# A change to a kernel

A Trainium2 kernel in Tile. Each change is traced through the code before it is run; then its result is given, and at the end why.

## The inputs

From the reference program:

~~~python
kernel_name = 'mk_xattn_ffn_d2_seqx_r8_87b434'
~~~

The reference program's inputs, by name, type and shape:

~~~text
x: float32 [32, 64, 512]
ctx_4096: float32 [32, 64, 512]
L0_xattn_Wq: float32 [512, 4096]
L0_xattn_bq: float32 [4096]
L0_xattn_Wkv: float32 [512, 2048]
L0_xattn_bkv: float32 [2048]
L0_xattn_Wo: float32 [4096, 512]
L0_xattn_bo: float32 [512]
L0_ffn_gate_w: float32 [512, 8]
L0_ffn_up_w: float32 [512, 1024]
L0_ffn_down_w: float32 [1024, 512]
L0_ffn_fc1_w: float32 [512, 256]
L0_ffn_fc2_w: float32 [256, 512]
L0_ffn_expert_w: float32 [256, 256]
L0_ffn_ln_gamma: float32 [512]
L0_ffn_ln_beta: float32 [512]
L1_xattn_wq: float32 [512, 512]
L1_xattn_wk: float32 [128, 512]
L1_xattn_wv: float32 [128, 512]
L1_xattn_wo: float32 [512, 512]
L1_xattn_ln_w: float32 [512]
L1_ffn_W_gate: float32 [512, 8]
L1_ffn_b_gate: float32 [8]
L1_ffn_W_e: float32 [8, 512, 512]
L1_ffn_b_e: float32 [8, 512]
~~~

## The kernel

This version passes the check below. Parts that the changes do not touch are left out, as marked.

~~~python
import math
from contextlib import ExitStack
import concourse.bass as bass
import concourse.tile as tile
from concourse import mybir
from concourse.masks import make_identity
from concourse._compat import with_exitstack
F32 = mybir.dt.float32
I32 = mybir.dt.int32
AF = mybir.ActivationFunctionType
ALU = mybir.AluOpType
AX = mybir.AxisListType
PSUM = bass.MemoryType.PSUM
P = 128
T = 2048
HID = 512
KT = HID // P
CH = 512
NC = T // CH
TT = CH // P
NG = 8
NE = 8
EPS = 1e-5
@with_exitstack
def layers(ctx: ExitStack, tc: tile.TileContext, a: dict, out: bass.AP):
    nc = tc.nc
    nc.scalar.preload_act_table_set("natural_log_exp_and_others")
    const = ctx.enter_context(tc.tile_pool(name="const", bufs=1))
    xpool = ctx.enter_context(tc.tile_pool(name="xres", bufs=1))
    small = ctx.enter_context(tc.tile_pool(name="small", bufs=4))
    banks = ExitStack()
    pools = {"psum": banks.enter_context(tc.tile_pool(name="psum", bufs=2, space=PSUM))}
    dram = ctx.enter_context(tc.tile_pool(name="dram", bufs=1, space=bass.MemoryType.DRAM))
    room = ExitStack()
    pools["work"] = room.enter_context(tc.tile_pool(name="work0", bufs=2))
    bufs = {"t8": 2, "t4": 2, "t2": 4}
    arena = xpool.tile([P, NE, KT, HID], F32, tag="arena", name="arena")
    cells = arena.rearrange("p e k n -> p (e k n)")
    def quarters(at, n):
        return cells[:, at : at + n * 512].rearrange("p (i k n) -> p i k n", k=2, n=256)
# ... lines 41 to 53 left out
    def t8(name):
        return pools["work"].tile([P, 4, 512], F32, tag="t8", name=name, bufs=bufs["t8"])
    def t4(name):
        return pools["work"].tile([P, 2, 512], F32, tag="t4", name=name, bufs=bufs["t4"])
    def t2(name):
        return pools["work"].tile([P, 512], F32, tag="t2", name=name, bufs=bufs["t2"])
    def ps_mm(name):
        return pools["psum"].tile(
            [P, 512], F32, tag="mm", name=name, bufs=pools.get("mm", 4)
        )
    def ps_sc(name):
        return pools["psum"].tile([P, 512], F32, tag="sc", name=name, bufs=2)
    def ps_sc2(name):
        return pools["psum"].tile([P, 2, 512], F32, tag="sc2", name=name, bufs=2)
    def ps_tr(name):
        return pools["psum"].tile([P, 512], F32, tag="tr", name=name, bufs=2)
    def accumulate(ps, pairs):
        for i, (lhsT, rhs) in enumerate(pairs):
            nc.tensor.matmul(ps, lhsT, rhs, start=(i == 0), stop=(i == len(pairs) - 1))
    def pin(ins):
        return tc.keep_in_program_order(ins)
    def accumulate_next(ps, pairs):
        for i, (lhsT, rhs) in enumerate(pairs):
            pin(
                nc.tensor.matmul(ps, lhsT, rhs, start=(i == 0), stop=(i == len(pairs) - 1))
            )
    weights = xpool.tile([P, 2, 5120], F32, tag="weights", name="weights")
    def rows(ap):
        return ap.rearrange("(k p) n -> p k n", p=P)
    def part(w, at, k, n):
        return w[:, at : at + k * n].rearrange("p (k n) -> p k n", k=k)
    def load_queries0(g, slot):
        wq = part(weights[:, slot], 0, KT, 512)
        nc.sync.dma_start(wq, rows(a["Wq"][:, g * 512 : (g + 1) * 512]))
        return wq
    def load_out0(g, slot):
        wo = part(weights[:, slot], 3072, 4, HID)
        nc.sync.dma_start(wo, rows(a["Wo"][g * 512 : (g + 1) * 512, :]))
        return wo
    def load_attn0(g, slot):
        return load_queries0(g, slot), load_out0(g, slot)
    def load_kv(g, value):
        w = part(weights[:, value], 2048, KT, 2 * P)
        at = (value * NG + g) * P
        nc.sync.dma_start(w, rows(a["Wkv"][:, at : at + 2 * P]))
        return w
    def load_up():
        w = weights[:, 0]
        up, latent = part(w, 0, KT, 1024), part(w, 4096, KT, 256)
        nc.sync.dma_start(up, rows(a["up_w"]))
        return up, latent
    def fold_latent(dst):
        fc1 = t4("fc1").rearrange("p a (b n) -> p (a b) n", n=256)
        nc.sync.dma_start(fc1, rows(a["fc1_w"]))
# ... lines 108 to 124 left out
    def load_down():
        w = weights[:, 1]
        down, fc2 = part(w, 0, 8, HID), part(w, 4096, 2, HID)
        nc.sync.dma_start(down, rows(a["down_w"]))
        nc.sync.dma_start(fc2, rows(a["fc2_w"]))
        return down, fc2
    def load_attn1():
        w = weights.rearrange("p i n -> p (i n)")
        kT = [w[:, i : i + CH] for i in (0, 512, 1024, 5632)]
        vb = [part(w, i, 8, P) for i in (1536, 2560, 3584, 4608)]
        wq, wo = part(w, 6144, KT, HID), part(w, 8192, 4, HID)
        wkv = t4("w_kv")
        wk, wv = (wkv[:, i, :].rearrange("p (k n) -> p k n", k=KT) for i in range(2))
        nc.sync.dma_start(wk, rows(a["wk1"]))
        nc.sync.dma_start(wv, rows(a["wv1"]))
        nc.sync.dma_start(wq, rows(a["wq1"]))
        nc.sync.dma_start(wo, rows(a["wo1"]))
        return wq, wk, wv, wo, kT, vb
    def load_experts(es):
        for e in es:
            nc.sync.dma_start(arena[:, e], rows(a["W_e"][e]))
    X = xpool.tile([P, NC * TT, HID], F32, tag="x", name="x")
    xs = [X[:, i, :] for i in range(NC * TT)]
    def load_ctx(c, dst):
        src = rows(a["ctxT"][:, c * CH : (c + 1) * CH])
        if len(dst.shape) == 4:
            for j in range(2):
                for i in range(2):
                    nc.sync.dma_start(
                        dst[:, 2 * j + i], src[:, 2 * j : 2 * j + 2, i * 256 : (i + 1) * 256]
                    )
        else:
            nc.sync.dma_start(dst, src)
# ... lines 158 to 168 left out
    def constant(name, shape, src):
        t = const.tile(shape, F32, tag=name, name=name)
        nc.gpsimd.dma_start(t, src)
        return t
    def gate_columns(name, src):
        t = const.tile([P, KT, 32], F32, tag=name, name=name)
        nc.gpsimd.memset(t, 0.0)
        nc.gpsimd.dma_start(t[:, :, 0:NE], rows(src))
        return t
    ident = const.tile([P, P], F32, tag="ident", name="ident")
    make_identity(nc, ident)
    bq = constant("bq", [P, 32], a["bqT"])
    bkv = constant("bkv", [P, 16], a["bkvT"])
    bo = constant("bo", [P, HID], a["bo"].broadcast_to([P, HID]))
    gate0 = gate_columns("gate0", a["gate_w"])
    ln_w = constant("ln_w", [P, KT], a["ln_wT"])
    gate1 = gate_columns("gate1", a["W_gate"])
    b_gate = constant("b_gate", [P, NE], a["b_gate"].broadcast_to([P, NE]))
    head_mask = const.tile([P, NG], F32, tag="head_mask", name="head_mask")
    nc.gpsimd.memset(head_mask, 1.0)
    nc.gpsimd.affine_select(
        out=head_mask, in_=head_mask, compare_op=ALU.is_ge, fill=0.0,
        base=0, pattern=[[-16, NG]], channel_multiplier=1,
    )
    nc.gpsimd.affine_select(
        out=head_mask, in_=head_mask, compare_op=ALU.is_ge, fill=0.0,
        base=15, pattern=[[16, NG]], channel_multiplier=-1,
    )
    odd_mask = const.tile([P, 2], F32, tag="odd_mask", name="odd_mask")
    nc.vector.tensor_reduce(
        odd_mask, head_mask.rearrange("p (i r) -> p r i", r=2), AX.X, ALU.add
    )
    pair_mask = const.tile([P, 32], F32, tag="pair_mask", name="pair_mask")
# ... lines 202 to 204 left out
    earlier = const.tile([P, NE, NE], F32, tag="earlier", name="earlier")
    nc.gpsimd.memset(earlier, 1.0)
    nc.gpsimd.affine_select(
        out=earlier, in_=earlier, compare_op=ALU.is_gt, fill=0.0,
        base=0, pattern=[[1, NE], [-1, NE]], channel_multiplier=0,
    )
    before = const.tile([P, P], F32, tag="before", name="before")
    nc.gpsimd.memset(before, 1.0)
    nc.gpsimd.affine_select(
        out=before, in_=before, compare_op=ALU.is_gt, fill=0.0,
        base=0, pattern=[[1, P]], channel_multiplier=-1,
    )
    ones = const.tile([P, P], F32, tag="ones", name="ones")
    nc.gpsimd.memset(ones, 1.0)
    steps = const.tile([P, 64], F32, tag="steps", name="steps")
    nc.gpsimd.iota(
        steps, pattern=[[1, 64]], base=0, channel_multiplier=0,
        allow_small_or_imprecise_dtypes=True,
    )
    FIRST = (NC - 1) * CH
    FULL = -(-(2 * FIRST - NE * (P - 1)) // P)
    COVER = (2 * FIRST + NE * (P - 1)) // P
    NB = (2 * T + NE * (P - 1)) // P
    xg = dram.tile([NE * T, HID], F32, name="xg")
    yg = dram.tile([NB * P, HID], F32, name="yg")
    start_row = const.tile([P, NE], F32, tag="start_row", name="start_row")
    nc.gpsimd.iota(
        start_row, pattern=[[T, NE]], base=0, channel_multiplier=0,
        allow_small_or_imprecise_dtypes=True,
    )
    zero = const.tile([P, P], F32, tag="zero", name="zero")
# ... lines 236 to 238 left out
    def clear_list(e):
        ins = nc.sync.dma_start(
            xg[e * T : (e + 1) * T, :].rearrange("(p m) (k n) -> p (m k) n", p=P, n=P),
            zero[:, None, :].broadcast_to([P, T // P * KT, P]),
        )
        clearings.append(ins.ins)
# ... lines 245 to 258 left out
    def gate_sums(parts, ps, name):
        for t in range(TT):
            s = slice(t * P, (t + 1) * P)
            pin(nc.tensor.transpose(ps[:, s], parts[:, s], ident))
        logits = small.tile([P, TT, NE], F32, tag="lg", name=f"lgs_{name}")
        pin(
            nc.vector.tensor_reduce(
                logits, ps.rearrange("p (t k e) -> p t e k", t=TT, k=KT)[:, :, 0:NE, :],
                AX.X, ALU.add,
            )
        )
        return logits
    def inv_sqrt(v, name):
        y = small.tile(v.shape, F32, tag="rsqrt", name=f"rs_{name}")
        nc.vector.tensor_scalar(
            y.bitcast(I32), v.bitcast(I32), -0.5, float(0x5F3759DF), ALU.mult, ALU.add
        )
        half = small.tile(v.shape, F32, tag="half", name=f"hf_{name}")
        nc.vector.tensor_scalar(half, v, -0.5, None, ALU.mult)
        u = small.tile(v.shape, F32, tag="newton", name=f"nw_{name}")
        for _ in range(3):
# ... lines 280 to 283 left out
    def first_inv_sqrt(v, name):
        y = small.tile(v.shape, F32, tag="rsqrt", name=f"rs_{name}")
        nc.scalar.activation(y, v, AF.Ln)
        nc.scalar.activation(y, y, AF.Exp, scale=-0.5)
        half = small.tile(v.shape, F32, tag="half", name=f"hf_{name}")
        nc.vector.tensor_scalar(half, v, -0.5, None, ALU.mult)
        u = small.tile(v.shape, F32, tag="newton", name=f"nw_{name}")
        nc.vector.tensor_tensor(u, y, y, ALU.mult)
        nc.vector.tensor_tensor(u, u, half, ALU.mult)
        nc.vector.scalar_tensor_tensor(y, u, 1.5, y, ALU.add, ALU.mult)
        return y
    def row_stats(tiles, name, rms=False, root=inv_sqrt, pinned=False):
        mv = small.tile([P, len(tiles), 2], F32, tag="mv", name=f"mv_{name}")
        for t, x in enumerate(tiles):
            st = small.tile([P, 6], F32, tag="bnst", name=f"st_{name}_{t}")
# ... lines 299 to 302 left out
        v = small.tile([P, len(tiles)], F32, tag="var", name=f"v_{name}")
# ... lines 304 to 310 left out
    def softmax(dst, ps, scale, name):
        d3 = dst.rearrange("p (g m) -> p g m", g=8)
        p3 = ps.rearrange("p (g m) -> p g m", g=8)
        mx = small.tile([P, 8], F32, tag="mx", name=f"mx_{name}")
        nc.vector.tensor_reduce(mx, p3, AX.X, ALU.max)
        nc.vector.tensor_tensor(d3, p3, mx[:, :, None].broadcast_to([P, 8, 64]), ALU.subtract)
        nc.scalar.activation(dst, dst, AF.Exp, scale=scale)
        sm = small.tile([P, 8], F32, tag="sm", name=f"sm_{name}")
        nc.vector.tensor_reduce(sm, d3, AX.X, ALU.add)
        rs = small.tile([P, 8], F32, tag="rs", name=f"rs_{name}")
        nc.vector.reciprocal(rs, sm)
        nc.vector.tensor_tensor(d3, d3, rs[:, :, None].broadcast_to([P, 8, 64]), ALU.mult)
    def chunk_stats(c, name, **how):
        return row_stats(xs[c * TT : (c + 1) * TT], name, **how)
    def q_heads(qT, h):
        v = qT.rearrange("p a (b n) -> p (a b) n", n=P)
        return v[:, (h // 2) * 8 : (h // 2) * 8 + 8, (h % 2) * 64 : (h % 2) * 64 + 64]
    def q_pair(qT, p, b):
        return qT.rearrange("p a (b n) -> p (a b) n", n=P)[:, p * 8 + b, :]
    def add_to_x(i, ps):
        nc.vector.tensor_tensor(xs[i], ps, xs[i], ALU.add)
    def left_sums(engine, a11, a12, a21, a22, sums):
        s1, s2, s4 = sums if isinstance(sums, list) else (sums[:, i] for i in range(3))
        engine.tensor_tensor(s1, a21, a22, ALU.add)
        engine.tensor_tensor(s2, s1, a11, ALU.subtract)
        engine.tensor_tensor(a21, a11, a21, ALU.subtract)
        engine.tensor_tensor(s4, a12, s2, ALU.subtract)
        return {"11": a11, "12": a12, "22": a22, "1": s1, "2": s2, "3": a21, "4": s4}
    def right_sums(engine, b11, b12, b21, b22, sums, t3=None):
        t1, t2, t4 = (sums[:, i] for i in range(3))
        t3 = b12 if t3 is None else t3
        engine.tensor_tensor(t1, b12, b11, ALU.subtract)
        engine.tensor_tensor(t2, b22, t1, ALU.subtract)
        engine.tensor_tensor(t3, b22, b12, ALU.subtract)
        engine.tensor_tensor(t4, b21, t2, ALU.subtract)
        return {"11": b11, "21": b21, "22": b22, "1": t1, "2": t2, "3": t3, "4": t4}
# ... lines 347 to 359 left out
    def w_quarters(w):
        return [w[:, 2 * i : 2 * i + 2, j * 256 : (j + 1) * 256] for i in range(2) for j in range(2)]
    class InOrder:
        def __init__(self, engine):
            self.engine = engine
        def tensor_tensor(self, *operands):
            pin(self.engine.tensor_tensor(*operands))
    adder = [InOrder(nc.gpsimd)]
    def add_bias(c):
        for x in xs[c * TT : (c + 1) * TT]:
            adder[0].tensor_tensor(x, x, bo, ALU.add)
# ... lines 371 to 398 left out
    def attn0_right(hx, engine):
        return right_sums(engine, hx[:, 0], hx[:, 1], hx[:, 2], hx[:, 3], hx[:, 4:7])
    kv_room = pools["work"].tile([P, 2, 2048], F32, tag="kv_room", name="kv_room", bufs=1)
# ... lines 402 to 409 left out
    kv_tiles = pools["work"].tile([P, 5, 512], F32, tag="kv", name="kv", bufs=1)
    kv_free, kv = list(range(5)), {}
    def kv_left(w, value):
        k11, k12, k21, k22 = (
            w[:, 2 * j : 2 * j + 2, i * P : (i + 1) * P] for i in range(2) for j in range(2)
        )
        return left_sums(adder[0], k11, k12, k21, k22, kv_sums[value])
    def ctx_right(c):
        x = ctx_q[c % 2]
        return right_sums(adder[0], x[:, 0], x[:, 1], x[:, 2], x[:, 3], ctx_sums[c % 2])
# ... lines 420 to 424 left out
        dst = [kv_tiles[:, kv[value, g + i, c], :] for i in range(2)]
# ... lines 426 to 440 left out
        def keep(ps, i, at):
            u = kept[at // 2][:, at % 2 * 256 : at % 2 * 256 + 256]
            if value:
                nc.scalar.copy(u, ps[:, 0:256])
            else:
                nc.scalar.activation(
                    u, ps[:, 0:256], AF.Identity, bias=bkv[:, g + i : g + i + 1]
                )
            return u
        def close(i, half, ps, u):
            ordered.tensor_tensor(
                dst[i][:, half * 256 : half * 256 + 256], ps[:, 0:256], u, ALU.add
            )
# ... lines 454 to 488 left out
    def kv_use(value, g, c):
        at = kv.pop((value, g, c))
        kv_free.append(at)
        return kv_tiles[:, at, :]
# ... lines 493 to 498 left out
        def with_bias(ps, heads, name):
            u = t2(f"{name}_{n}")
            for m in range(2):
                nc.scalar.activation(
                    u[:, m * 256 : (m + 1) * 256], ps[:, m * 256 : (m + 1) * 256], AF.Identity,
                    bias=bq[:, 4 * g + 2 * heads + m : 4 * g + 2 * heads + m + 1],
                )
            return u
        def close(heads, half, ps, u):
            pin(
                nc.vector.tensor_tensor(
                    q5[:, heads, :, 4 * half : 4 * half + 4, :],
                    ps.rearrange("p (m b q) -> p m b q", m=2, q=64),
                    u.rearrange("p (m b q) -> p m b q", m=2, q=64),
                    ALU.add,
                )
            )
# ... lines 516 to 540 left out
    def attn0_scores(g, c, qT):
        n = f"a{g}_{c}"
        kT = kv_use(0, g, c)
        at = t4(f"at_{n}")
        for p in range(2):
            sc = ps_sc(f"sc_{n}_{p}")
            for b in range(8):
                s = slice(b * 64, (b + 1) * 64)
                accumulate_next(sc[:, s], [(q_pair(qT, p, b), kT[:, s])])
            softmax(at[:, p, :], sc, 1.0 / math.sqrt(128), f"{n}_{p}")
        return at
    def attn0_turn(g, c, at):
        n = f"o{g}_{c}"
        atT = t4(f"atT_{n}").rearrange("p a (b q) -> p (a b) q", q=2 * P)
        atT = atT.rearrange("p t (i q) -> p t i q", i=2)
        for p in range(2):
            pt = ps_mm(f"pt_{n}_{p}").rearrange("p (t n) -> p t n", t=TT)
            for t in range(TT):
                pin(
                    nc.tensor.transpose(pt[:, t, :], at[:, p, t * P : (t + 1) * P], ident)
                )
            nc.scalar.copy(atT[:, :, p, :], pt)
        return atT
# ... lines 564 to 585 left out
        def add(tokens, half, ps):
            i = c * TT + 2 * tokens
            dst = X[:, i : i + 2, half * 256 : (half + 1) * 256]
            nc.vector.tensor_tensor(dst, ps.rearrange("p (m n) -> p m n", m=2), dst, ALU.add)
# ... lines 590 to 615 left out
    def open_visit(v):
        w = w_next
        k11, k12, k21, k22 = w_quarters(w[0])
        visits[v] = {"w": w, "q": left_sums(adder[0], k11, k21, k12, k22, wq_sums)}
    def kv_chunk(p, j):
        return 2 * (2 * p // NG) + j, 2 * p % NG
    def make_kv(value, p, j):
        c, g = kv_chunk(p, j)
        attn0_kv(value, g, c, kv_lefts[value], ctx_rights[c])
# ... lines 625 to 634 left out
    NP = NC // 2 * NG // 2
# ... lines 636 to 649 left out
        for _ in range(3):
            next(q, None)
        for _ in range(2):
# ... lines 653 to 660 left out
        for _ in range(3):
# ... lines 662 to 717 left out
    pools["work"] = ctx.enter_context(tc.tile_pool(name="work", bufs=2))
# ... lines 719 to 746 left out
    def ffn_route(c, parts):
        n = f"f{c}"
        logits = gate_sums(parts, ps_sc(f"lg_{n}"), n)
        top = small.tile([P, TT, NE], F32, tag="top", name=f"top_{n}")
        for t in range(TT):
            nc.vector.max(top[:, t, :], logits[:, t, :])
        rw = small.tile([P, TT], F32, tag="rw", name=f"rw_{n}")
        nc.vector.tensor_tensor(rw, top[:, :, 0], top[:, :, 1], ALU.add)
        return rw
# ... lines 756 to 768 left out
    def ffn_up(c, right):
        hs = [t8(f"hs_f{c}_{j}").rearrange("p i (k n) -> p i k n", k=2) for j in range(2)]
        def half(j):
            n, left = f"f{c}_{j}", ups[j]
            def keep(ps, name):
                u = t2(f"{name}_{n}")
                nc.scalar.copy(u, ps)
                return u
            def close(block, ps, u):
                h = hs[j][:, block].rearrange("p k n -> p (k n)")
                nc.vector.tensor_tensor(h, ps, u, ALU.add)
                nc.scalar.activation(h, h, AF.Relu)
                nc.gpsimd.tensor_tensor(h, h, h, ALU.mult)
# ... lines 782 to 807 left out
        for _ in range(7):
# ... lines 809 to 821 left out
        def both(left, right):
            return [(lefts[j][left], downs[j][right]) for j in range(2)]
        def add(tokens, half, ps):
            dst = s8[:, 2 * tokens : 2 * tokens + 2, half * 256 : (half + 1) * 256]
            nc.vector.tensor_tensor(dst, ps.rearrange("p (m n) -> p m n", m=2), dst, ALU.add)
# ... lines 827 to 873 left out
    pools["psum"] = banks.enter_context(tc.tile_pool(name="psum1", bufs=2, space=PSUM))
# ... lines 875 to 903 left out
    def norm_row(c, t, stats, h, i=None):
        mv, rstd = stats
        i = t if i is None else i
        pin(
            nc.vector.tensor_scalar(
                h, xs[c * TT + t], mv[:, i, 0:1], rstd[:, i : i + 1], ALU.subtract, ALU.mult
            )
        )
    def turn_row(t, h, res, name):
        pt = ps_tr(f"pt_{name}_{t}").rearrange("p (k n) -> p k n", k=KT)
        for k in range(KT):
            pin(
                nc.tensor.transpose(pt[:, k, :], h[:, k * P : (k + 1) * P], ident)
            )
        nc.scalar.copy(res[:, :, t * P : (t + 1) * P], pt)
    def attn1_mask(c, b):
        i = (c * 8 + b) % 4
        kb = key_slots[:, i * P : (i + 1) * P]
        pin(
            nc.gpsimd.tensor_tensor(
                kb.rearrange("p (r m) -> p r m", r=2),
                kT1[c][:, None, b * 64 : (b + 1) * 64].broadcast_to([P, 2, 64]),
                odd_mask[:, :, None].broadcast_to([P, 2, 64]),
                ALU.mult,
            )
        )
        return kb
    def attn1_scores(c, b, qT, kb):
# ... lines 932 to 940 left out
        for u in range(2):
            s4 = sc[u][:, :, 0:256].rearrange("p i (g m) -> p i g m", m=64)
            a4 = at[:, 2 * u : 2 * u + 2, :].rearrange("p i (g m) -> p i g m", m=64)
            mx = small.tile([P, 2, 4], F32, tag="mx", name=f"mx_{n}_{u}")
# ... lines 945 to 994 left out
    def attn1_out(k, oT, halves):
        for i in halves:
            pp = shared.pop() if shared else ps_mm(f"pp_{k}_{i}")[:, 0:256]
            ss = slice(256 * i, 256 * i + 256)
            accumulate_next(pp, [(oT[:, j, :], wo1[:, j, ss]) for j in range(4)])
            x = xs[k][:, ss]
            nc.vector.tensor_tensor(x, pp, x, ALU.add)
    def attn1_queries(c, rT, qT, j, halves):
        for i in halves:
            pq = ps_mm(f"pq_b{c}_{j}_{i}")
            shared[:] = [pq[:, 256:512]]
            pq = pq[:, 0:256]
            ss = slice(256 * i, 256 * i + 256)
            accumulate_next(
                pq, [(wq1[:, k, j * P : (j + 1) * P], rT[:, k, ss]) for k in range(KT)]
            )
            nc.scalar.copy(
                q_heads(qT, j)[:, 4 * i : 4 * i + 4], pq.rearrange("p (b q) -> p b q", q=64)
            )
    counts, slots = [], {}
    def route_parts(c, fT):
        n = f"e{c}"
        return gate_parts(gate1, lambda k: fT[:, k, :], ps_tr(f"gp_{n}"), n)
    def route_keep(c, parts):
# ... lines 1019 to 1025 left out
        rank = small.tile([P, TT, NE], F32, tag="rank", name=f"rank_{n}", bufs=2)
# ... lines 1027 to 1029 left out
        tmp = t2(f"cmp_{n}").rearrange("p (i t e f) -> p i t e f", i=2, t=TT, e=NE)
# ... lines 1031 to 1040 left out
        keep = small.tile([P, TT, NE], F32, tag="keep", name=f"keep_{n}")
        pin(nc.vector.tensor_scalar(keep, rank, 1.5, None, ALU.is_lt))
        return keep
    def route_places(c, keep):
# ... lines 1045 to 1049 left out
        tot = small.tile([P, 2, TT, NE], F32, tag="tot", name=f"tot_{n}", bufs=2)
        pin(nc.vector.tensor_copy(tot, cnt[:, 0:64].rearrange("p (i t e) -> p i t e", i=2, t=TT)))
        run = small.tile([P, TT + 1, NE], F32, tag="run", name=f"run_{n}", bufs=2)
        if counts:
            pin(nc.vector.tensor_copy(run[:, 0, :], counts[-1]))
        else:
            pin(nc.vector.memset(run[:, 0, :], 0.0))
        for t in range(TT):
            pin(nc.vector.tensor_tensor(run[:, t + 1, :], run[:, t, :], tot[:, 1, t, :], ALU.add))
        counts.append(run[:, TT, :])
        pos = small.tile([P, TT, NE], F32, tag="pos", name=f"pos_{n}")
        pin(nc.vector.tensor_tensor(pos, tot[:, 0], run[:, 0:TT, :], ALU.add))
        slots[c] = (pos, keep)
        return chosen(pos, keep, start_row, n)
    scatters, full_loads = {c: [] for c in range(NC)}, []
    def route_row(c, h, at, t, r):
# ... lines 1066 to 1075 left out
        if c == NC - 1:
            for load in full_loads:
                tc.declare_no_dep(ins, load, reason="rows of full blocks are others")
        for clearing in clearings:
            tc.add_manual_dep(ins, clearing.name, waits, reason="cleared before")
        scatters[c].append(ins)
    def chosen(pos, keep, offset, name):
        q = small.tile([P, TT, NE], F32, tag="q", name=f"q_{name}", bufs=2)
        if len(offset.shape) == 2:
            offset = offset[:, None, :].broadcast_to([P, TT, NE])
        pin(nc.vector.tensor_tensor(q, pos, offset, ALU.add))
        pin(nc.vector.tensor_tensor(q, q, keep, ALU.mult))
        two = small.tile([P, 2, TT], F32, tag="two", name=f"two_{name}", bufs=2)
        pin(nc.vector.tensor_reduce(two[:, 1, :], q, AX.X, ALU.max))
        pin(nc.vector.tensor_reduce(two[:, 0, :], q, AX.X, ALU.add))
        pin(nc.vector.tensor_tensor(two[:, 0, :], two[:, 0, :], two[:, 1, :], ALU.subtract))
        at = small.tile([P, 2, TT], I32, tag=f"at_{name}", name=f"at_{name}", bufs=1)
        pin(nc.vector.tensor_copy(at, two))
        return at
    def whole_blocks(dst, count, op, name):
        cmp = t2(f"cmp_{name}")[:, 0 : NE * 16].rearrange("p (e t) -> p e t", e=NE)
        first = 1 if op == ALU.is_ge else 0
        scaled = small.tile([P, NE], F32, tag="scaled", name=f"sc_{name}", bufs=2)
        pin(nc.vector.tensor_scalar(scaled, count, 1.0 / P, None, ALU.mult))
        pin(
            nc.vector.tensor_tensor(
                cmp, scaled[:, :, None].broadcast_to([P, NE, 16]),
                steps[:, None, first : first + 16].broadcast_to([P, NE, 16]), op,
            )
        )
        pin(nc.vector.tensor_reduce(dst, cmp, AX.X, ALU.add))
    num = const.tile([P, 3, NE], F32, tag="num", name="num")
    slot = const.tile([P, 3, NE], F32, tag="slot", name="slot")
    block = const.tile([P, 3, NE], F32, tag="block", name="block")
    shift = const.tile([P, 3, NE], F32, tag="shift", name="shift")
    def lay_class(k, before, name):
        tmp = t2(f"lay_{name}")[:, 0 : NE * NE].rearrange("p (e f) -> p e f", e=NE)
        pin(
            nc.vector.tensor_tensor(
                tmp, num[:, k, None, :].broadcast_to([P, NE, NE]), earlier, ALU.mult
            )
        )
        pin(nc.vector.tensor_reduce(slot[:, k, :], tmp, AX.X, ALU.add))
        if before is not None:
            pin(nc.vector.tensor_scalar(slot[:, k, :], slot[:, k, :], before, None, ALU.add))
        pin(nc.vector.tensor_tensor(shift[:, k, :], slot[:, k, :], block[:, k, :], ALU.subtract))
        pin(nc.vector.tensor_scalar(shift[:, k, :], shift[:, k, :], float(P), None, ALU.mult))
    def class_slots(j0, j1, classes, name):
        nb, ns = j1 - j0, classes * NE - 1
        flat = [x[0:1].rearrange("p k e -> p (k e)") for x in (num, slot, block)]
        tmp = t4(f"own_{name}").rearrange("p a n -> p (a n)")
        own = tmp[0:1, 0 : nb * ns].rearrange("p (j s) -> p j s", s=ns)
        ends = small.tile([1, 3, 3 * NE], F32, tag="ends", name=f"ends_{name}", bufs=1)[:, :, 0:ns]
        pin(nc.vector.tensor_tensor(ends[:, 0], flat[1][:, 0:ns], flat[0][:, 0:ns], ALU.add))
        pin(nc.vector.memset(ends[:, 1], 1.0))
        for k in range(1, classes):
            pin(nc.vector.memset(ends[:, 1, k * NE - 1 : k * NE], 1.0 - NE))
        pin(
            nc.vector.tensor_tensor(
                ends[:, 2], flat[2][:, 1 : ns + 1], flat[2][:, 0:ns], ALU.subtract
            )
        )
        pin(nc.vector.tensor_tensor(ends[:, 2], ends[:, 2], flat[0][:, 0:ns], ALU.subtract))
        at = small.tile([1, 2, 24], F32, tag="blk", name=f"blk_{name}", bufs=1)[:, :, 0:nb]
        for i in range(2):
            pin(
                nc.vector.tensor_tensor(
                    own,
                    ends[:, 0, None, :].broadcast_to([1, nb, ns]),
                    steps[0:1, j0:j1, None].broadcast_to([1, nb, ns]),
                    ALU.is_le,
                )
            )
            pin(
                nc.vector.tensor_tensor(
                    own, own, ends[:, 1 + i, None, :].broadcast_to([1, nb, ns]), ALU.mult
                )
            )
            pin(nc.vector.tensor_reduce(at[:, i, :], own, AX.X, ALU.add))
        e, b = at[:, 0, :], at[:, 1, :]
        pin(nc.vector.tensor_tensor(b, b, steps[0:1, j0:j1], ALU.add))
        pin(nc.vector.tensor_scalar(b, b, float(T // P - 1), float(P), ALU.min, ALU.mult))
        pin(nc.vector.scalar_tensor_tensor(b, e, float(T), b, ALU.mult, ALU.add))
        bi = small.tile([1, 2, 24], I32, tag="bi", name=f"bi_{name}", bufs=2)[:, :, 0:nb]
        pin(nc.vector.tensor_copy(bi, at))
        return bi
    def close_full():
        pin(nc.vector.memset(block[:, 0, :], 0.0))
        whole_blocks(num[:, 0, :], counts[NC - 2], ALU.is_ge, "full")
        lay_class(0, None, "0")
        yield
        whole_blocks(block[:, 2, :], counts[NC - 2], ALU.is_gt, "cover")
        pin(nc.vector.tensor_copy(block[:, 1, :], num[:, 0, :]))
        pin(nc.vector.tensor_tensor(num[:, 1, :], block[:, 2, :], num[:, 0, :], ALU.subtract))
        yield
        yield class_slots(0, FULL, 1, "full")
    def close_rest():
        whole_blocks(num[:, 2, :], counts[NC - 1], ALU.is_gt, "all")
        pin(nc.vector.tensor_tensor(num[:, 2, :], num[:, 2, :], block[:, 2, :], ALU.subtract))
        total = small.tile([P, 2], F32, tag="total", name="total", bufs=1)
        pin(nc.vector.tensor_reduce(total[:, 0:1], num[:, 0, :], AX.X, ALU.add))
        pin(nc.vector.tensor_reduce(total[:, 1:2], block[:, 2, :], AX.X, ALU.add))
        lay_class(1, total[:, 0:1], "1")
        lay_class(2, total[:, 1:2], "2")
        return class_slots(FULL, NB, 3, "rest")
    def token_rows(c):
        pos, keep = slots[c]
        k = 0 if c < NC - 1 else 1
        n = f"r{c}"
        wide = [P, TT, NE]
        edge = small.tile([P, 2, NE], F32, tag="edge", name=f"edge_{n}", bufs=2)
        pin(nc.vector.tensor_scalar(edge[:, 0, :], block[:, k + 1, :], float(P), None, ALU.mult))
        pin(nc.vector.tensor_tensor(edge[:, 1, :], shift[:, k, :], shift[:, k + 1, :], ALU.subtract))
        off = small.tile([P, TT, NE], F32, tag="off", name=f"off_{n}", bufs=2)
        pin(nc.vector.tensor_tensor(off, pos, edge[:, 0, None, :].broadcast_to(wide), ALU.is_lt))
        pin(nc.vector.tensor_tensor(off, off, edge[:, 1, None, :].broadcast_to(wide), ALU.mult))
        pin(
            nc.vector.tensor_tensor(
                off, off, shift[:, k + 1, None, :].broadcast_to(wide), ALU.add
            )
        )
        return chosen(pos, keep, off, n)
    def load_rows(j0, j1):
        base = 0 if j0 < FULL else FULL
        xr = t8(f"xr_{j0}")
        for j in range(j0, j1):
            v = nc.values_load(
                tables[base][0:1, 1, j - base : j - base + 1], engines=[mybir.EngineType.SP],
                min_val=0, max_val=NE * T - P,
                skip_runtime_bounds_check_because="an expert's list and a block within it",
            )
            load = nc.sync.dma_start(xr[:, j - j0, :], xg[bass.ds(v, P), :]).ins
            for c in range(NC):
                for ins in scatters[c]:
                    if j < FULL and c == NC - 1:
                        tc.declare_no_dep(load, ins, reason="rows of full blocks are others")
                    else:
                        tc.add_manual_dep(load, ins.name, waits, reason="all rows are written")
            if j < FULL:
                full_loads.append(load)
        return xr
    def block_turn(j, xr):
        pt = ps_tr(f"px_{j}").rearrange("p (k n) -> p k n", k=KT)
        for k in range(KT):
            pin(nc.tensor.transpose(pt[:, k, :], xr[:, k * P : (k + 1) * P], ident))
        xT = t2(f"xT_{j}").rearrange("p (k n) -> p k n", k=KT)
        nc.scalar.copy(xT, pt)
        return xT
    def block_expert(j, xT):
        base = 0 if j < FULL else FULL
        v = [
            nc.values_load(
                tables[base][0:1, 0, j - base : j - base + 1], engines=[e],
                min_val=0, max_val=NE - 1,
                skip_runtime_bounds_check_because="a count of lists, less than NE",
            )
            for e in (mybir.EngineType.PE, mybir.EngineType.DVE)
        ]
        py = ps_mm(f"py_{j}")
# ... lines 1235 to 1237 left out
        )
        y = t2(f"y_{j}")
        pin(nc.vector.tensor_tensor(y, py, be1[:, bass.ds(v[1], 1), :], ALU.add))
        nc.scalar.activation(y, y, AF.Relu, scale=0.5)
        nc.scalar.dma_start(yg[j * P : (j + 1) * P, :], y)
    def gather(c, t, at, ys):
        slots_of = COVER if c < NC - 1 else NB
        for r in range(2):
            nc.gpsimd.indirect_dma_start(
                out=ys[:, r, :],
                out_offset=None,
                in_=yg[0 : slots_of * P, :],
                in_offset=bass.IndirectOffsetOnAxis(ap=at[:, r, t : t + 1], axis=0),
            )
    def combine(c, t, ys):
        x = xs[c * TT + t]
        pin(nc.vector.tensor_tensor(ys[:, 0, :], ys[:, 0, :], ys[:, 1, :], ALU.add))
        pin(nc.vector.tensor_tensor(x, x, ys[:, 0, :], ALU.add))
        nc.sync.dma_start(out[(c * TT + t) * P : (c * TT + t + 1) * P, :], x)
# ... lines 1257 to 1259 left out
    def rows_step(c, t0):
        n = f"b{c}"
        if t0 == 0:
            prep["rT", c] = t8(f"rT_{n}")
        prep["hb", c, t0] = [t2(f"h_{n}_{t}") for t in (t0, t0 + 1)]
        for i in range(2):
            norm_row(c, t0 + i, prep["stats", c], prep["hb", c, t0][i])
    def turn_step(c, t0):
        for i in range(2):
            turn_row(t0 + i, prep["hb", c, t0][i], prep["rT", c], f"b{c}")
    def route_step(c, step):
        n = f"e{c}"
        if step in ("rows0", "rows2"):
            t0 = int(step[-1])
            if t0 == 0:
                prep["h"] = route_rows if c < NC - 2 else t8(f"h_{n}")
            stats = row_stats(
                [xs[c * TT + t0 + i] for i in range(2)], f"{n}_{t0}", root=first_inv_sqrt
            )
            for i in range(2):
                norm_row(c, t0 + i, stats, prep["h"][:, t0 + i, :], i)
        elif step in ("turn0", "turn2"):
            t0 = int(step[-1])
            if t0 == 0:
                prep["fT"] = route_T if c < NC - 2 else t8(f"fT_{n}")
            for t in (t0, t0 + 1):
                turn_row(t, prep["h"][:, t, :], prep["fT"], n)
        elif step == "logits":
            prep["parts"] = route_parts(c, prep["fT"])
        elif step == "ranks":
            prep["keep"] = route_keep(c, prep["parts"])
        elif step == "places":
            at = route_places(c, prep["keep"])
            sends.extend((c, prep["h"], at, t, r) for t in range(TT) for r in range(2))
    sends, tables, kb, ats = [], {}, {}, {}
    vs = [attn1_keys(0)]
    prep["rT", 0] = t8("rT_b0")
    for t in range(TT):
        turn_row(t, rows_b0[t], prep["rT", 0], "b0")
# ... lines 1299 to 1316 left out
    ROUTE = {
        0: ["rows0"], 1: ["turn0"], 3: ["rows2"], 4: ["turn2"], 5: ["logits"], 6: ["places"]
    }
    ROUTE_LAST = {0: ["rows0"], 1: ["turn0"], 2: ["turn2"], 3: ["logits"]}
    mixes = {}
    def mix_slot(k):
        if k % 4 == 0 and k // 4 == NC - 1:
            last = t8("mix_last")
            mixes.update({k + i: last[:, i, :] for i in range(4)})
        return mixes.get(k, mix_slots[k % 4]).rearrange("p (j q) -> p j q", j=4)
    oTs = {}
    NI = 8 * NC
    for i in range(NI + 1):
# ... lines 1330 to 1332 left out
        if i < NI:
            ats[i] = attn1_scores(c, b, prep["qT", c], kb.pop(i))
        if i in (1, 3):
            attn1_blocks((i + 3) // 2, *vs[(i + 3) // 2])
        if i > 0:
            atT = attn1_turn(*divmod(i - 1, 8), ats.pop(i - 1))
        if c + 1 < NC:
            if b == 0:
                prep["qT", c + 1] = t8(f"qT_b{c + 1}")
            attn1_queries(c + 1, prep["rT", c + 1], prep["qT", c + 1], b // 2, (b % 2,))
        if 0 < c < NC:
            for step in (ROUTE if c + 1 < NC else ROUTE_LAST).get(b, ()):
                route_step(c - 1, step)
        if c + 2 < NC:
            if b == 4:
                prep["stats", c + 2] = chunk_stats(c + 2, f"b{c + 2}", rms=True)
            elif b == 5:
                rows_step(c + 2, 0)
            elif b == 6:
                turn_step(c + 2, 0)
                rows_step(c + 2, 2)
            elif b == 7:
                turn_step(c + 2, 2)
        if c == NC - 1 and b == 1:
            for e in range(NE):
                nc.sync.dma_start(
                    be1[:, e, :], a["b_e"][e : e + 1, :].broadcast_to([P, HID])
                )
        if i > 0:
# ... lines 1362 to 1364 left out
        if i > 2:
            k = (i - 3) // 2
            if c == NC - 1 and b > 0 or c == NC:
                if i % 2 == 1:
                    attn1_out(k, oTs.pop(k), (0, 1))
            else:
                attn1_out(k, oTs[k], (1 - i % 2,))
        if 0 < c < NC and b == (5 if c + 1 < NC else 3):
            route_step(c - 1, "ranks")
        elif c == NC - 1 and b == 4:
            route_step(c - 1, "places")
        if c == NC - 1 and b == 1:
            route_step(c - 1, "rows2")
        if c == NC - 1 and b == 5:
            closing = close_full()
        if c == NC - 1 and b >= 5:
            tables[0] = next(closing)
        if c == NC - 1 and b == 7:
            route_step(NC - 1, "rows0")
        for _ in range(2 if c + 1 < NC else 3):
            if sends:
                route_row(*sends.pop(0))
        if c == NC - 1 and b == 1:
            load_experts(range(5, NE))
    assert not sends
    xr, turned, waiting, back = {}, None, [], 0
    def send_back(c, t):
        nonlocal back
        ys = weights[:, 1, back % 5 * 1024 : (back % 5 + 1) * 1024]
        back += 1
        ys = ys.rearrange("p (r n) -> p r n", r=2)
        gather(c, t, slots[c], ys)
        waiting.append((c, t, ys))
    between = {
        2: ["rows2"], 5: ["turn2"], 6: ["logits"], 7: ["ranks"],
        8: ["places"],
    }
    left = [(c, t) for c in range(NC - 1) for t in range(TT)]
    loads = [(j, min(j + 4, FULL)) for j in range(0, FULL, 4)]
    loads += [(j, min(j + 4, NB)) for j in range(FULL, NB, 4)]
    for m in range(NB + 1):
        xT = turned
        if m < NB:
            if loads and loads[0][0] == m:
                j0, j1 = loads.pop(0)
                rows_m = load_rows(j0, j1)
                xr.update({j: rows_m[:, j - j0, :] for j in range(j0, j1)})
            if m == 0:
                route_step(NC - 1, "turn0")
            turned = block_turn(m, xr.pop(m))
        if m > 0:
            block_expert(m - 1, xT)
        if m == 1:
            attn1_out(NC * TT - 1, oTs.pop(NC * TT - 1), (0, 1))
        for step in between.get(m, ()):
            route_step(NC - 1, step)
        for _ in range(2):
            if sends:
                route_row(*sends.pop(0))
        if m == 9:
            tables[FULL] = close_rest()
        elif m > 16 and m - 17 < NC:
            slots[m - 17] = token_rows(m - 17)
        if m >= COVER and left:
            for _ in range(2 - m % 2):
                if left:
                    send_back(*left.pop(0))
        for _ in range(2 - m % 2 if COVER + 2 <= m < NB else 0):
            combine(*waiting.pop(0))
    assert not sends and not left
    for t in range(TT):
        send_back(NC - 1, t)
        combine(*waiting.pop(0))
    while waiting:
        combine(*waiting.pop(0))
def kernel(
    x, ctx_4096, L0_xattn_Wq, L0_xattn_bq, L0_xattn_Wkv, L0_xattn_bkv, L0_xattn_Wo,
# ... lines 1442 to 1444 left out
):
# ... lines 1446 to 1477 left out
    for name, v in laid.items():
        v = np.ascontiguousarray(v)
        arrays[f"in_{name}"] = v
        aps[name] = nc.dram_tensor(
            f"in_{name}", v.shape, mybir.dt.from_np(v.dtype), kind="ExternalInput"
        ).ap()
    out = nc.dram_tensor("out_0", (T, HID), F32, kind="ExternalOutput").ap()
# ... lines 1485 to 1489 left out
~~~

## The check

Each version is built for the chip and then run in the instruction-level simulator with its race detector on. The run must end, and the outputs must be finite and agree with the reference within bounds. A version can fail by a data race, a semaphore race, a deadlock, NaN or inf, wrong values, a read of memory that it has not written, or a refusal by the build. The simulator fills memory that was never written with NaN and refuses most reads of bytes that still belong to an earlier tile. Tile gives a tile its slot at its first write; tiles of one tag take their slots in the order in which the code first writes them, while other ready work may be reordered; a deadlock over slots is found when the kernel is built.

## Change 1, to the kernel above

~~~diff
--- before.py
+++ after.py
@@ -224,6 +224,7 @@
     FIRST = (NC - 1) * CH
     FULL = -(-(2 * FIRST - NE * (P - 1)) // P)
     COVER = (2 * FIRST + NE * (P - 1)) // P
+    EARLY = max((2 * (NC - 2) * CH + NE * (P - 1)) // P, FULL + NE)
     NB = (2 * T + NE * (P - 1)) // P
     xg = dram.tile([NE * T, HID], F32, name="xg")
     yg = dram.tile([NB * P, HID], F32, name="yg")
@@ -1104,28 +1105,43 @@
             )
         )
         pin(nc.vector.tensor_reduce(dst, cmp, AX.X, ALU.add))
-    num = const.tile([P, 3, NE], F32, tag="num", name="num")
-    slot = const.tile([P, 3, NE], F32, tag="slot", name="slot")
-    block = const.tile([P, 3, NE], F32, tag="block", name="block")
-    shift = const.tile([P, 3, NE], F32, tag="shift", name="shift")
-    def lay_class(k, before, name):
+    num = const.tile([P, 6, NE], F32, tag="num", name="num")
+    slot = const.tile([P, 6, NE], F32, tag="slot", name="slot")
+    block = const.tile([P, 6, NE], F32, tag="block", name="block")
+    shift = const.tile([P, 6, NE], F32, tag="shift", name="shift")
+    begun = const.tile([P, 2, NE], F32, tag="begun", name="begun")
+    full = const.tile([P, NE], F32, tag="full", name="full")
+    late = const.tile([P, 3, NE], F32, tag="late", name="late")
+    ends_at = const.tile([P, 6], F32, tag="ends_at", name="ends_at")
+    def sums_before(dst, count, name):
         tmp = t2(f"lay_{name}")[:, 0 : NE * NE].rearrange("p (e f) -> p e f", e=NE)
         pin(
             nc.vector.tensor_tensor(
-                tmp, num[:, k, None, :].broadcast_to([P, NE, NE]), earlier, ALU.mult
-            )
-        )
-        pin(nc.vector.tensor_reduce(slot[:, k, :], tmp, AX.X, ALU.add))
-        if before is not None:
-            pin(nc.vector.tensor_scalar(slot[:, k, :], slot[:, k, :], before, None, ALU.add))
+                tmp, count[:, None, :].broadcast_to([P, NE, NE]), earlier, ALU.mult
+            )
+        )
+        pin(nc.vector.tensor_reduce(dst, tmp, AX.X, ALU.add))
+    def lay_class(k, name):
+        sums_before(slot[:, k, :], num[:, k, :], name)
+        if k > 0:
+            pin(
+                nc.vector.tensor_scalar(
+                    slot[:, k, :], slot[:, k, :], ends_at[:, k - 1 : k], None, ALU.add
+                )
+            )
+        pin(
+            nc.vector.tensor_tensor(
+                ends_at[:, k : k + 1], slot[:, k, NE - 1 : NE], num[:, k, NE - 1 : NE], ALU.add
+            )
+        )
         pin(nc.vector.tensor_tensor(shift[:, k, :], slot[:, k, :], block[:, k, :], ALU.subtract))
         pin(nc.vector.tensor_scalar(shift[:, k, :], shift[:, k, :], float(P), None, ALU.mult))
     def class_slots(j0, j1, classes, name):
         nb, ns = j1 - j0, classes * NE - 1
         flat = [x[0:1].rearrange("p k e -> p (k e)") for x in (num, slot, block)]
-        tmp = t4(f"own_{name}").rearrange("p a n -> p (a n)")
+        tmp = t8(f"own_{name}").rearrange("p a n -> p (a n)")
         own = tmp[0:1, 0 : nb * ns].rearrange("p (j s) -> p j s", s=ns)
-        ends = small.tile([1, 3, 3 * NE], F32, tag="ends", name=f"ends_{name}", bufs=1)[:, :, 0:ns]
+        ends = small.tile([1, 3, 6 * NE], F32, tag="ends", name=f"ends_{name}", bufs=1)[:, :, 0:ns]
         pin(nc.vector.tensor_tensor(ends[:, 0], flat[1][:, 0:ns], flat[0][:, 0:ns], ALU.add))
         pin(nc.vector.memset(ends[:, 1], 1.0))
         for k in range(1, classes):
@@ -1160,40 +1176,74 @@
         pin(nc.vector.tensor_copy(bi, at))
         return bi
     def close_full():
-        pin(nc.vector.memset(block[:, 0, :], 0.0))
-        whole_blocks(num[:, 0, :], counts[NC - 2], ALU.is_ge, "full")
-        lay_class(0, None, "0")
+        v = nc.vector
+        whole_blocks(full, counts[NC - 2], ALU.is_ge, "full")
+        pin(v.tensor_tensor(num[:, 0, :], begun[:, 0, :], full, ALU.min))
+        lay_class(0, "0")
         yield
-        whole_blocks(block[:, 2, :], counts[NC - 2], ALU.is_gt, "cover")
-        pin(nc.vector.tensor_copy(block[:, 1, :], num[:, 0, :]))
-        pin(nc.vector.tensor_tensor(num[:, 1, :], block[:, 2, :], num[:, 0, :], ALU.subtract))
+        c, behind = late[:, 0, :], late[:, 1, :]
+        pin(v.tensor_tensor(c, full, num[:, 0, :], ALU.subtract))
+        sums_before(behind, c, "c")
+        pin(v.tensor_scalar(behind, behind, ends_at[:, 0:1], -1.0, ALU.add, ALU.mult))
+        pin(v.tensor_scalar(behind, behind, float(FULL), 0.0, ALU.add, ALU.max))
+        pin(v.tensor_tensor(num[:, 1, :], behind, c, ALU.min))
+        pin(v.memset(block[:, 0, :], 0.0))
+        pin(v.tensor_copy(block[:, 1, :], num[:, 0, :]))
+        lay_class(1, "1")
         yield
-        yield class_slots(0, FULL, 1, "full")
+        yield class_slots(0, FULL, 2, "full")
     def close_rest():
-        whole_blocks(num[:, 2, :], counts[NC - 1], ALU.is_gt, "all")
-        pin(nc.vector.tensor_tensor(num[:, 2, :], num[:, 2, :], block[:, 2, :], ALU.subtract))
-        total = small.tile([P, 2], F32, tag="total", name="total", bufs=1)
-        pin(nc.vector.tensor_reduce(total[:, 0:1], num[:, 0, :], AX.X, ALU.add))
-        pin(nc.vector.tensor_reduce(total[:, 1:2], block[:, 2, :], AX.X, ALU.add))
-        lay_class(1, total[:, 0:1], "1")
-        lay_class(2, total[:, 1:2], "2")
-        return class_slots(FULL, NB, 3, "rest")
+        v = nc.vector
+        whole_blocks(begun[:, 1, :], counts[NC - 2], ALU.is_gt, "cover")
+        pin(v.tensor_tensor(num[:, 2, :], begun[:, 0, :], num[:, 0, :], ALU.subtract))
+        pin(v.tensor_tensor(num[:, 3, :], late[:, 0, :], num[:, 1, :], ALU.subtract))
+        pin(v.tensor_tensor(num[:, 4, :], begun[:, 1, :], full, ALU.subtract))
+        pin(v.tensor_tensor(num[:, 4, :], num[:, 4, :], num[:, 2, :], ALU.subtract))
+        whole_blocks(num[:, 5, :], counts[NC - 1], ALU.is_gt, "all")
+        pin(v.tensor_tensor(num[:, 5, :], num[:, 5, :], begun[:, 1, :], ALU.subtract))
+        pin(v.tensor_copy(block[:, 2, :], full))
+        pin(v.tensor_tensor(block[:, 3, :], num[:, 0, :], num[:, 1, :], ALU.add))
+        pin(v.tensor_copy(block[:, 4, :], full))
+        pin(v.tensor_copy(block[:, 5, :], begun[:, 1, :]))
+        for k in range(2, 6):
+            lay_class(k, str(k))
+        pin(v.tensor_tensor(late[:, 1, :], shift[:, 2, :], shift[:, 4, :], ALU.subtract))
+        pin(v.tensor_tensor(late[:, 1, :], late[:, 1, :], num[:, 2, :], ALU.mult))
+        pin(v.tensor_tensor(late[:, 2, :], late[:, 1, :], shift[:, 4, :], ALU.add))
+        return class_slots(FULL, NB, 6, "rest")
     def token_rows(c):
         pos, keep = slots[c]
-        k = 0 if c < NC - 1 else 1
         n = f"r{c}"
         wide = [P, TT, NE]
-        edge = small.tile([P, 2, NE], F32, tag="edge", name=f"edge_{n}", bufs=2)
-        pin(nc.vector.tensor_scalar(edge[:, 0, :], block[:, k + 1, :], float(P), None, ALU.mult))
-        pin(nc.vector.tensor_tensor(edge[:, 1, :], shift[:, k, :], shift[:, k + 1, :], ALU.subtract))
+        if c < NC - 2:
+            top, below = shift[:, 2, :], [(block[:, 2, :], shift[:, 0, :])]
+        elif c == NC - 2:
+            top, below = late[:, 2, :], [
+                (block[:, 2, :], shift[:, 3, :]),
+                (block[:, 3, :], shift[:, 1, :]),
+                (block[:, 1, :], shift[:, 0, :]),
+            ]
+        else:
+            top, below = shift[:, 5, :], [(block[:, 5, :], late[:, 2, :])]
         off = small.tile([P, TT, NE], F32, tag="off", name=f"off_{n}", bufs=2)
-        pin(nc.vector.tensor_tensor(off, pos, edge[:, 0, None, :].broadcast_to(wide), ALU.is_lt))
-        pin(nc.vector.tensor_tensor(off, off, edge[:, 1, None, :].broadcast_to(wide), ALU.mult))
-        pin(
-            nc.vector.tensor_tensor(
-                off, off, shift[:, k + 1, None, :].broadcast_to(wide), ALU.add
-            )
-        )
+        low = small.tile([P, TT, NE], F32, tag="low", name=f"low_{n}", bufs=2)
+        pin(nc.vector.tensor_copy(off, top[:, None, :].broadcast_to(wide)))
+        for i, (edge_block, own_shift) in enumerate(below):
+            edge = small.tile([P, 2, NE], F32, tag="edge", name=f"edge_{n}_{i}", bufs=2)
+            pin(nc.vector.tensor_scalar(edge[:, 0, :], edge_block, float(P), None, ALU.mult))
+            pin(nc.vector.tensor_tensor(edge[:, 1, :], own_shift, top, ALU.subtract))
+            pin(
+                nc.vector.tensor_tensor(
+                    low, pos, edge[:, 0, None, :].broadcast_to(wide), ALU.is_lt
+                )
+            )
+            pin(
+                nc.vector.tensor_tensor(
+                    low, low, edge[:, 1, None, :].broadcast_to(wide), ALU.mult
+                )
+            )
+            pin(nc.vector.tensor_tensor(off, off, low, ALU.add))
+            top = own_shift
         return chosen(pos, keep, off, n)
     def load_rows(j0, j1):
         base = 0 if j0 < FULL else FULL
@@ -1241,7 +1291,7 @@
         nc.scalar.activation(y, y, AF.Relu, scale=0.5)
         nc.scalar.dma_start(yg[j * P : (j + 1) * P, :], y)
     def gather(c, t, at, ys):
-        slots_of = COVER if c < NC - 1 else NB
+        slots_of = EARLY if c < NC - 2 else COVER if c < NC - 1 else NB
         for r in range(2):
             nc.gpsimd.indirect_dma_start(
                 out=ys[:, r, :],
@@ -1375,6 +1425,8 @@
             route_step(c - 1, "places")
         if c == NC - 1 and b == 1:
             route_step(c - 1, "rows2")
+        if c == NC - 2 and b == 7:
+            whole_blocks(begun[:, 0, :], counts[NC - 3], ALU.is_gt, "early")
         if c == NC - 1 and b == 5:
             closing = close_full()
         if c == NC - 1 and b >= 5:
@@ -1425,11 +1477,10 @@
             tables[FULL] = close_rest()
         elif m > 16 and m - 17 < NC:
             slots[m - 17] = token_rows(m - 17)
-        if m >= COVER and left:
-            for _ in range(2 - m % 2):
-                if left:
-                    send_back(*left.pop(0))
-        for _ in range(2 - m % 2 if COVER + 2 <= m < NB else 0):
+        if m >= EARLY and left:
+            assert m >= COVER or left[0][0] < NC - 2
+            send_back(*left.pop(0))
+        if m >= EARLY + 2 and waiting:
             combine(*waiting.pop(0))
     assert not sends and not left
     for t in range(TT):
~~~

### Trace

**Step 1. The diff, hunk by hunk.**
- Constants: `EARLY` is added.
- Layout tiles: `num`, `slot`, `block`, `shift` grow from 3 to 6 classes. New const tiles `begun`, `full`, `late`, `ends_at`. `sums_before` is split out of `lay_class`, which now takes its offset from `ends_at[:, k - 1 : k]`.
- `class_slots`: the scratch moves from tag `t4` to tag `t8`, and `ends` widens to 6 * NE.
- `close_full`, `close_rest`: rewritten for two and six classes. The memset of `block[:, 0, :]` changes place.
- `token_rows`: a chain of edges replaces the single edge, with a new tag `low`.
- `gather`: the `yg` range for c < 2 becomes `EARLY` blocks.
- Attention loop: `whole_blocks(begun[:, 0, :], counts[NC - 3], ...)` at c = 2, b = 7.
- Block loop: `send_back` from m = EARLY, `combine` from m = EARLY + 2, one each per trip.

**Step 2. Constants.** NC = 4 and FIRST = 1536. FULL = ceil(2056 / 128) = 17. COVER = 4088 // 128 = 31. NB = 5112 // 128 = 39. EARLY = max(3064 // 128, 25) = max(23, 25) = 25.

**Step 3. Is `counts[1]` there at c = 2, b = 7?** `ROUTE` has `6: ["places"]`, so at c = 2, b = 6 `route_step(1, "places")` runs `counts.append(run[:, TT, :])`. That is entry 1. `run` has two slots: run_e2 takes the slot of run_e0, and run_e3 takes that of run_e1. The read of run_e1 comes before run_e3 is written at m = 8. `close_rest` at m = 9 reads counts[2] and counts[3], which are the last two `run` tiles, so both still hold their slots. This closes. `begun[:, 0, :]` is written by the last reduce in `whole_blocks`, before `close_full` reads it.

**Step 4. `close_full`, first resume.** It starts at c = 3, b = 5: `closing = close_full()` and then `tables[0] = next(closing)`, which runs to the first `yield`. In order:
- `whole_blocks(full, counts[NC - 2], ALU.is_ge, "full")` writes `full`.
- `num[:, 0, :]` is written as the minimum of `begun[:, 0, :]` and `full`; both have been written.
- `lay_class(0, "0")`: `sums_before` writes `slot[:, 0, :]` from `num[:, 0, :]` and `earlier`. With k = 0 the offset is skipped. `ends_at[:, 0:1]` is written from slot and num. Then comes `nc.vector.tensor_tensor(shift[:, k, :], slot[:, k, :], block[:, k, :], ALU.subtract)` with k = 0.

Who wrote `block[:, 0, :]` before that subtract? `block = const.tile([P, 6, NE], ...)` only names the tile. In the earlier code the first line of `close_full` was `pin(nc.vector.memset(block[:, 0, :], 0.0))`, and the diff removes it. The new memset stands after the first `yield`, behind `sums_before(behind, c, "c")`, and so runs at b = 6. The other writes of `block` are classes 1 (b = 6) and 2 to 5 (m = 9). None comes before b = 5.

**Step 5. Could the scheduler put the memset ahead of the read?** Both the subtract and the memset are wrapped in `pin`, which is `tc.keep_in_program_order`, and both are on `nc.vector`. In the code the subtract comes first, so the memset becomes a write after a read of the same bytes and cannot satisfy that read. The subtract therefore takes 8 values per partition that nothing has written under that name. The tile is the only one of its tag in `const`, which gives it its own bytes, so no earlier owner supplies zeros.

**Step 6. Would the bad value be repaired later?** `shift[:, 0, :]` is computed only in `lay_class(0, "0")`, called once. `token_rows` uses it for c < 2 through `(block[:, 2, :], shift[:, 0, :])` and for c = 2. The NaN fill would reach `off` through `low`, since NaN times 0 is still NaN, and from there the gather indices. The first bad event is still the read at b = 5.

**Step 7. Second and third resumes.** At b = 6 `late`, `num[:, 1, :]` and blocks 0 and 1 are written before `lay_class(1, "1")`, which reads `block[:, 1, :]` and `ends_at[:, 0:1]`. At b = 7 `class_slots(0, 17, 2, ...)` reads flat columns 0 to 15 of num, slot and block, all written by then. The fault is thus confined to class 0's shift.

**Step 8. `class_slots` shapes and slots.** For the rest: nb = 22, ns = 47, so 1034 elements, which would overflow the 1024 of a `t4` and fits the 2048 of a `t8`. `ends` holds 48 columns and 47 are used. At b = 7 the other `t8` tile with uses traced later is `mix_last` at most, since `sends` emptied at b = 6. At m = 9 `h_e3` and `xr_8` are held, and own_rest is a third. The unchanged code already needs h_e3, xr_0 and fT_e3 together at m = 0, so three slots exist. No cycle shows.

**Step 9. `close_rest`.** `begun[:, 1, :]` and `num` 2 to 5 are written first, then `block` 2 to 5, then `lay_class(2..5)`. Each reads an `ends_at` column that the previous one wrote. `late[:, 2, :]` is written from shift 2 and 4. Each read there has its writer.

**Step 10. Do early tokens lie below slot 25?** Class 0 plus class 1 ends at max(17, N0). Class 2 has at most one block per expert, since floor(counts[2] / 128) is at least ceil(counts[1] / 128) - 1. If N0 is at most 17 the end is at most 25; otherwise it is at most 23. At m = 25 `block_expert(24)` is traced before `send_back`, so all rows of `yg[0 : 25 * P]` have writers.

**Step 11. The tail loop.** Sends run at m = 25 to 36. Entries of c = 2 start at m = 33, above COVER, so the assert holds. Combines run from m = 27 and leave at most three waiting before a pop, within the five `ys` areas. `left` is empty at the end.

**Step 12. Weighing.** The one certain fault is the read of `block[:, 0, :]` in `lay_class(0, "0")` ahead of its first write, met on every schedule because both instructions are pinned on one engine. The NaN it would carry is only a consequence. The forecast is a refused read of memory never written.

Verdict before the run: it reads memory that it has not written, or goes out of bounds (chance of passing: 3 in 100).

### Result

The version read memory that it had not written, or went out of bounds.

~~~text
RuntimeError: Attempt to read data for sbuf tensor block_8237 (id: 735) accessed memory that's uninitialized
~~~

## Trying a fix

Step 4 already has the fault: block_8237 in the message is likely the const tile `block`, and the uninitialized bytes are its class 0, subtracted inside `lay_class(0, "0")` before the moved memset. Writing the zeros ahead of that call, in the first resume, cures it; no other class has the slip.

~~~diff
--- before.py
+++ after.py
@@ -1180,4 +1180,5 @@
         whole_blocks(full, counts[NC - 2], ALU.is_ge, "full")
         pin(v.tensor_tensor(num[:, 0, :], begun[:, 0, :], full, ALU.min))
+        pin(v.memset(block[:, 0, :], 0.0))
         lay_class(0, "0")
         yield
@@ -1188,5 +1189,4 @@
         pin(v.tensor_scalar(behind, behind, float(FULL), 0.0, ALU.add, ALU.max))
         pin(v.tensor_tensor(num[:, 1, :], behind, c, ALU.min))
-        pin(v.memset(block[:, 0, :], 0.0))
         pin(v.tensor_copy(block[:, 1, :], num[:, 0, :]))
         lay_class(1, "1")
~~~

The zeros now precede the class 0 subtract on the same pinned engine, and nothing overwrites them, so `shift[:, 0, :]` and the later `class_slots` reads are defined. No tile or space is added. What remains is whatever the first failure hid: the six-class layout and the earlier gathers. Their arithmetic checks out (slot 25, 1034 of 2048 elements, at most three `ys` waiting), so a pass is likely. Chance of passing: 88 in 100.

The patched version passed the check.

The patched version ran to its end with outputs within bounds, so the read fault is gone and none was hidden behind it in this check; it was not run on a chip. The patch cures the fault: the zeros are the wanted start of class 0, and the two hunks only move one instruction between stages. Since nothing else differs, the pass shows that the refused bytes were those of `block[:, 0, :]`. It gives up no part of the change. The hunks were not run separately, and no other place needed mending for this check.

## Why change 1 failed

The rule that decides the case comes from the check: bytes must be written before they are read, and a name given by `const.tile` writes nothing. In the original kernel the memset was the first line of `close_full`, which protected the same read.

The kernel could go wrong on a chip too (not run). By the code, leftover bytes enter `shift[:, 0, :]`, which `token_rows` turns into gather indices; leftovers that were zero, or too small to change the sums, would give the right ones, and others could give wrong ones.

The trace in hindsight. The forecast was right. Step 4 decided it, by asking who wrote `block[:, 0, :]` before the b = 5 subtract; step 5 closed off reordering. Step 7 has one small slip: with ns = 15, `class_slots` reads columns 0 to 14 of num and slot and 0 to 15 of block; all of them are written by then, so its conclusion stands. Step 8 infers three `t8` slots and the uses of `mix_last` while the printed `bufs` gives `t8` two buffers and the lines that would raise that count, like the code that calls `mix_slot`, are left out; the patched version keeps the same `t8` scratch, so that doubt is settled for the build and simulator. Its pass also bears out the outcome of steps 9 to 11 for the test's inputs. The trace named no second fault, and none showed.

To carry over. When one-time setup is split into generator stages or a helper is generalised to more classes, check for each class index that every operand the helper reads is written before that read: in the helper itself, earlier in the same stage, or in a stage or other code that has already run.
